# A change to a kernel

A Trainium2 kernel in raw Bass. Each change is traced through the code before it is run; then its result is given, and at the end why.

## The inputs

From the reference program:

~~~python
kernel_name = 'mk_audio_tower_d1_tok_audfeat512_r4_8bbcc0'
~~~

The reference program's inputs, by name, type and shape:

~~~text
x: float32 [8, 750, 128]
L0_tok_WQ: float32 [3, 128, 128]
L0_tok_WK: float32 [3, 128, 128]
L0_tok_WV: float32 [3, 128, 128]
L0_tok_BQ: float32 [128]
L0_tok_BK: float32 [128]
L0_tok_BV: float32 [128]
L0_attn_expand: float32 [128, 544]
L0_attn_project: float32 [256, 128]
L0_attn_position_bias_mult: float32 []
L0_ffn_router_w: float32 [64, 128]
L0_ffn_w1: float32 [512, 128]
L0_ffn_b1: float32 [512]
L0_ffn_w2: float32 [128, 512]
L0_ffn_b2: float32 [128]
~~~

## The kernel

This version passes the check below. Parts that the changes do not touch are left out, as marked.

~~~python
from contextlib import ExitStack
import concourse.bass as bass
from concourse import mybir
F32 = mybir.dt.float32
BF16 = mybir.dt.bfloat16
U32 = mybir.dt.uint32
ALU = mybir.AluOpType
ACT = mybir.ActivationFunctionType
AX = mybir.AxisListType
P = 128
B, LX = 8, 750
TAPS = 3
L = LX - TAPS + 1
NT = -(-L // P)
LP = NT * P
REST = L - (NT - 1) * P
HALF = L // 2
NH, DH = 8, 16
GH = 4
NG = NH // GH
KS = 6 * DH
KM = KS + 2
STEPS = NG * 2 * NT
LAG = 9
# ... lines 25 to 30 left out
QT = NT // 2
QL = QT * P
# ... lines 33 to 38 left out
def rows(t):
    return P if t < NT - 1 else REST
# ... lines 41 to 47 stand in the diff
        return ctx.enter_context(nc.psum_tensor(name, shape, dt))
    def sem(name):
        return ctx.enter_context(nc.semaphore(name))
# ... lines 51 to 60 left out
    parts = {n: sb("parts_" + n, [P, 3, LP], BF16) for n in "qk"}
# ... lines 62 to 72 left out
    ps_pv = psum("ps_pv", [P, 512], F32)
# ... lines 74 to 105 left out
    mx_turned = sem("b_mx_turned")
    mx_copied = sem("b_mx_copied")
# ... lines 108 to 115 stand in the diff
        return 4 * n - 2 + ("q", "k", "v0", "v1").index(which) + 1
    def bank_of(n, i):
        if n == 0:
            return ps_a[:, i, :] if i < 5 else ps_pv
# ... lines 120 to 124 left out
    def replicate_q(eng, n, u, t):
        eng.dma_start(q_rep[DH * t:DH * (t + 1), n % 2, u, :, :],
                      parts["q"][:, Q_PART[t], QL * u:QL * (u + 1)]).then_inc(q_rep_done[u], 16)
    def replicate_k(eng, n, g, t):
        eng.dma_start(k_rep[DH * t:DH * (t + 1), n % 2, GH * g:GH * (g + 1), :],
                      parts["k"][GH * DH * g:GH * DH * (g + 1), K_PART[t], :]).then_inc(k_rep_done[g], 16)
    def probs_step(it, s):
        cb, cs = (it, s - LAG) if s >= LAG else (it - 1, s + STEPS - LAG)
# ... lines 133 to 138 left out
    def _(sp):
# ... lines 140 to 176 left out
        for it in range(B):
# ... lines 178 to 209 left out
    def _(pool):
# ... lines 211 to 222 left out
        def first_third(i):
            w, cols, _ = first_piece(i)
            pool.wait_ge(p_mid, i + 1)
            pool.tensor_tensor(parts[w][:, 2, cols], qk_e[:, "qk".index(w), cols], parts[w][:, 1, cols], ALU.subtract).then_inc(p_split, 1)
# ... lines 227 to 244 left out
        for it in range(B):
# ... lines 246 to 285 left out
    def _(act):
# ... lines 287 to 295 left out
        def first_high(i):
            w, cols, _ = first_piece(i)
            act.wait_ge(z_copied, i + 1)
            act.copy(parts[w][:, 0, cols], qk_z[:, "qk".index(w), cols]).then_inc(p_hi, 1)
        def first_middle(i):
            w, cols, _ = first_piece(i)
# ... lines 302 to 385 left out
        for it in range(B + 1):
            if it in (1, B - 2):
                ahead["bias_exp"](act, it // (B - 2))
            for s in range(STEPS):
                c = probs_step(it, s)
                for j in range(GH):
                    if c and (it < B or j % 2 == 0):
                        cb, cs = c
# ... lines 394 to 405 left out
    def _(dve):
# ... lines 407 to 422 left out
        def first_residue(i):
            w, cols, _ = first_piece(i)
# ... lines 425 to 427 left out
        def copy_qk(n, i):
# ... lines 429 to 434 left out
            dve.tensor_scalar(qk_z[:, w, cols], bank_of(n, i)[:, 0:HALF], b_col["qk"[w]][:, 0:1], None, ALU.add).then_inc(z_copied, 1)
        def copy_v(n, r):
# ... lines 437 to 440 left out
            dve.tensor_tensor(v_z[:, t].rearrange("p (n d) -> p n d", d=P),
                              bank_of(n, 4 + r)[:, 0:nt * P].rearrange("p (n d) -> p n d", d=P),
                              bv_row[:, :].unsqueeze(1).broadcast_to([P, nt, P]), ALU.add).then_inc(z_copied, 1)
# ... lines 444 to 447 left out
        def elu_v(n, r):
            t, nt = slice(4 * r * P, (4, NT)[r] * P), (4, 2)[r]
            dve.wait_ge(z_negd, passed(n, f"v{r}"))
            if n > 1:
                dve.wait_ge(pv_done, (n - 1) * STEPS)
# ... lines 453 to 466 stand in the diff
            if m > 0:
# ... lines 468 to 473 left out
        def row_max(it, s, c):
# ... lines 475 to 477 left out
            if c < 2:
                col += c * QT
                dve.tensor_reduce(neg_max[0:rows(t), 0, col:col + 1], ps_a[0:rows(t), c, :], AX.X, ALU.max, negate=True).then_inc(sc_max, 1)
# ... lines 481 to 484 left out
        def between(it, s, c):
            n, at = it + 1, (s, c)
            if n < B:
                if at == (0, 0):
                    copy_qk(n, 1)
                if it > 0 and at in ((3, 1), (6, 0)):
                    copy_qk(n, 2 + (s - 3) // 3)
                if at in ((11, 0), (12, 0)):
                    copy_v(n, ((11, 0), (12, 0)).index(at))
                if it > 0 and at == (2, 2):
                    elu_qk(n, "q")
                if it > 0 and at == (10, 0):
                    elu_qk(n, "k")
                if at in ((15, 2), (18, 0)):
                    elu_v(n, ((15, 2), (18, 0)).index(at))
            if at == (21, 1) and n + 1 < B:
                copy_qk(n + 1, 0)
            if at == (1, 0) and it > 0:
                maxima(it - 1, 3)
            if at in ((6, 0), (12, 1), (18, 0)):
                maxima(it, s // 6 - 1)
# ... lines 506 to 512 stand in the diff
                elu_qk(n, "qk"[(s - 9) // 2])
            if it > 1 and at in ((19, 0), (20, 0), (20, 1), (22, 0)):
                part = ((19, 0), (20, 0), (20, 1), (22, 0)).index(at)
                if part == 0:
                    for done in spread_done:
                        dve.wait_ge(done, SPREAD * (it - 1))
                ahead["statistics"](dve, it - 2, plain_wait, part)
            if it == 1 and at == (13, 0):
                ahead["bias_sigmoid"](dve, 0)
            if it == B - 2 and at in ((13, 0), (14, 0), (15, 0)):
                ahead["normalise"](dve, 0, 2 * (s - 13), 2 * (s - 13) + 2)
            if it == B - 1 and at == (3, 1):
                ahead["repeat_weights"](dve)
            if 2 <= it <= 5 and at in ((13, 0), (15, 0)):
                ahead["bias_sigmoid"](dve, 2 * it - 3 + s // 15)
        def last(s):
            if s == 0:
                maxima(B - 1, 3)
            if s in (0, 1):
                ahead["row_max"](dve, first_bank(2 * s), 0, 2 * s)
                ahead["row_max"](dve, first_bank(2 * s + 1), 0, 2 * s + 1)
            if s in (2, 3):
                ahead["row_max"](dve, first_bank(s + 2), 0, s + 2)
            if s == 3:
# ... lines 537 to 544 stand in the diff
                        dve.wait_ge(done, SPREAD * (B - 1))
                ahead["statistics"](dve, B - 2, plain_wait, s - 6)
# ... lines 547 to 554 left out
        for it in range(B):
# ... lines 556 to 562 left out
    def _(pe):
        held = []
        def take(reader, value):
            if held:
                pe.wait_ge(*held.pop())
            held.append((reader, value))
            return ps_misc
# ... lines 570 to 652 left out
        def turn_maxima(mb, k):
            m = mb * QUARTERS + k
            bank = take(mx_copied, m + 1)
# ... lines 656 to 672 left out
        for _ in range(9):
# ... lines 674 to 689 left out
        def apply_group(it, s):
            p = s - LAG - 3
            cb, cs = (it, p) if p >= 0 else (it - 1, p + STEPS)
# ... lines 693 to 741 left out
        def last_step(s, c):
# ... lines 743 to 760 left out
            if s == 5:
                ahead["turn_max"](pe, take(ahead["S"]["y_maxT"], 1), 0)
        for it in range(B):
            for s in range(0, STEPS, 3):
# ... lines 765 to 770 stand in the diff
FFN = 512
# ... lines 772 to 775 left out
def gated_ahead(nc, ctx, hall, expand, project, pos_mult, router_T, w1_T, b1, w2_T, b2):
    def sb(name, shape, dt):
        return ctx.enter_context(nc.sbuf_tensor(name, shape, dt))
    def sem(name):
        return ctx.enter_context(nc.semaphore(name))
    expand_sb = sb("expand_sb", [P, 2 * QK + 2 * E2], F32)
    qk_w = sb("qk_w", [P, 2, 6, QK], F32)
# ... lines 783 to 799 left out
    take_out = sb("take_out", [KS, 2, 2], F32)
# ... lines 801 to 808 left out
    nx2T = sb("nx2T", [P, LP], F32)
# ... lines 810 to 816 stand in the diff
    loaded = sem("g_loaded")
    made = sem("g_made")
    by_term = sem("g_by_term")
# ... lines 820 to 828 stand in the diff
    first_qk = sem("g_first_qk")
    first_z = sem("g_first_z")
    first_split = sem("g_first_split")
    def scale(n, which, t=None):
        return rs_all[:, bass.ds((n * 3 + which) * NT + (t or 0), NT if t is None else 1)]
    def load(sp):
        for dst, src in ((expand_sb[:, :], expand), (project_sb[:, :, :], project.rearrange("(a p) n -> p a n", a=2)),
                         (router_sb[:, :], router_T), (w1_sb[:, :], w1_T), (w2_sb[:, :, :], w2_T.rearrange("(f p) n -> p f n", f=NF)),
                         (b1_col[:, :], b1), (b2_row[:, :], bass.AP(tensor=b2.tensor, offset=0, ap=[[0, P], [1, P]]))):
            sp.dma_start(dst, src).then_inc(loaded, 16)
    def load_mult(sp):
        sp.dma_start(mult_col[:, :], bass.AP(tensor=pos_mult.tensor, offset=0, ap=[[0, P], [1, 1]])).then_inc(mult_loaded, 16)
    def distances(pool):
        count = [0]
        def step(ins):
            count[0] += 1
            ins.then_inc(dist_made, 1)
            pool.wait_ge(dist_made, count[0])
# ... lines 847 to 853 left out
    def constants(pool):
        count = [0]
        def step(ins):
            count[0] += 1
            ins.then_inc(made, 1)
            pool.wait_ge(made, count[0])
        def select(t, op, fill, base, per_partition, per_column):
            step(pool.affine_select(out=t, in_=t, compare_op=op, fill=fill, base=base,
                                    pattern=[[per_column, t.shape[-1]]], channel_multiplier=per_partition))
# ... lines 863 to 871 left out
        step(pool.memset(ones_bf[:, :], 1.0))
        step(pool.memset(take_out[:, :, :], 0.0))
        for n, which, edges in ((0, 0, ((3, -1.0),)), (0, 1, ((5, -1.0),)),
# ... lines 875 to 883 stand in the diff
    def bias_exp(act, k):
# ... lines 885 to 889 left out
    def bias_sigmoid(dve, k):
# ... lines 891 to 893 left out
        else:
            cols = slice(L * (k - 1) // PIECES, L * k // PIECES)
            dve.reciprocal(bias_fac[:, cols], bias_fac[:, cols]).then_inc(biased, 1)
    def repeat_weights(dve):
# ... lines 898 to 903 stand in the diff
                dve.bn_stats(st2[:, t, :], hall[:, bass.ds(n * LP + t * P, P)]).then_inc(S["x_stat"], 1)
        if part in (None, 3):
            wait_apart(dve, S["x_pool"], n * 8 + 8)
            wait_apart(dve, S["x_stat"], n * NT + NT)
            for t in range(NT):
                dve.bn_aggr(mv2[:, t, :], st2[:, t, :]).then_inc(S["x_agg"], 1)
    def start_scales(pool):
        pool.memset(half_neg[:, :], -0.5).then_inc(S["x_pool"], 8)
    def scales(pool, n, wait_apart):
        def step(k, ins):
            ins.then_inc(S["x_pool"], 1)
            wait_apart(pool, S["x_pool"], n * 8 + k + 9)
        r, nmr, r2 = (scale(n, i) for i in range(3))
        wait_apart(pool, S["x_agg"], n * NT + NT)
# ... lines 918 to 925 left out
    def second_norm(pool, n, wait_apart):
        wait_apart(pool, S["x_nx1"], n + 1)
        if not isinstance(n, int) or n > 0:
            wait_apart(pool, S["x_turned"], n)
        pool.tensor_tensor(nx2[:, :, :], nx1[:, :, :], scale(n, 2).unsqueeze(2).broadcast_to([P, NT, P]),
                           ALU.mult).then_inc(S["x_nx2"], 1)
    def normalise(dve, n, lo=0, hi=NT):
        dve.wait_ge(S["x_pool"], n * 8 + 12)
        if not isinstance(n, int) or n > 0:
            dve.wait_ge(S["x_hn"], n)
# ... lines 936 to 938 left out
        if hi == NT:
            last.then_inc(S["x_nx1"], 1)
    def turn_first(pe, take, half):
        if half == 0:
            pe.wait_ge(made, N_MADE)
            pe.wait_ge(S["x_nx2"], 1)
        bank = take(first_copied, 1) if half == 0 else take(S["x_nx2T"], 1)
        for t in range(4 * half, (4, NT)[half]):
            last = pe.transpose(bank[:, (t - 4 * half) * P:(t - 4 * half + 1) * P], nx2[:, t, :], ident[:, :])
        last.then_inc(S["x_turned"] if half else first_turned, 1)
    def turned_first(act, bank, half):
        act.wait_ge(S["x_turned"] if half else first_turned, 1)
        lo, hi = 4 * half * P, (4, NT)[half] * P
        act.copy(nx2T[:, lo:hi], bank[:, 0:hi - lo]).then_inc(S["x_nx2T"] if half else first_copied, 1)
    def qk_first(pe, take, i):
# ... lines 954 to 960 stand in the diff
    def z_first(act, bank, i):
        act.wait_ge(first_qk, i + 1)
        act.copy(left_a[:, i // 2, HALF * (i % 2):HALF * (i % 2) + HALF], bank[0:KS, 0:HALF]).then_inc(first_z, 1)
    def split_first(pool, j):
# ... lines 965 to 971 stand in the diff
        step(2, pool.tensor_tensor(left_a[:, j, :], left_a[:, j, :], parts, ALU.add))
        step(3, pool.tensor_copy(part_b[:, j, :], left_a[:, j, :]))
# ... lines 974 to 985 stand in the diff
                                 start=False, stop=True)
        last.then_inc(S["y_sc"], 1)
    def row_max(dve, o, n, t):
        if n == 0 and t == 0:
            dve.wait_ge(made, N_MADE)
# ... lines 991 to 998 left out
    def turn_max(pe, o, n):
        pe.wait_ge(S["y_split"], n + 1)
        pe.transpose(o[:, 0:P // 2].bitcast(BF16), nmax_parts[:, :], ident_bf[:, :]).then_inc(S["y_turned_max"], 1)
    def turned_max(act, o, n):
        act.wait_ge(S["y_turned_max"], n + 1)
        if n > 0:
            act.wait_ge(S["y_rows"], n * 16)
# ... lines 1006 to 1012 stand in the diff
    return dict(
        expand_sb=expand_sb, by_term=by_term, biased=biased, bias_exp=bias_exp,
        bias_sigmoid=bias_sigmoid, repeat_weights=repeat_weights, qk_w=qk_w, project_sb=project_sb,
# ... lines 1016 to 1018 left out
        bias_fac=bias_fac, take_out=take_out, half_neg=half_neg, mv2=mv2, st2=st2, rs=rs, nx1=nx1,
        nx2=nx2, hn=hn, loaded=loaded, made=made, S=S, N_MADE=N_MADE, load=load, load_mult=load_mult, distances=distances,
        constants=constants, statistics=statistics, scales=scales, start_scales=start_scales,
# ... lines 1022 to 1028 stand in the diff
    items = []
    def add(yes, unit, *named):
        items.extend((name, unit, i, banks) for name, i, banks in named if yes)
    scores = [("scores", t, 1 if P * (t + 1) <= 512 else 2) for t in range(NT)]
    scores_T = [("scores_T", k, 1 if L - P * k <= 512 else 2) for k in range(NT)]
    if it == 0:
# ... lines 1035 to 1041 stand in the diff
    add(w, it - 2, ("ffn2", 2, 1))
    add(z, it - 1, ("turn3", 0, 2))
    add(x, it + 1, ("turn2", 0, 2))
    add(it > 0 and y, it, *scores[3:NT])
# ... lines 1046 to 1059 stand in the diff
    return items
def places():
    at, bank = {}, 0
    for it in range(-1, B + 2):
        for name, unit, i, banks in order_of(it):
            if bank + banks > 8:
                bank = 0
            at[name, unit, i] = (bank, banks)
# ... lines 1068 to 1075 stand in the diff
        return ctx.enter_context(nc.semaphore(name))
    by_term, expand_sb, qk_w, project_sb, router_sb = (G[n] for n in "by_term expand_sb qk_w project_sb router_sb".split())
    w1_sb, w2_sb, b1_col, b2_row = (G[n] for n in "w1_sb w2_sb b1_col b2_row".split())
    ident, ident_bf, mask_q, mask_k = (G[n] for n in "ident ident_bf mask_q mask_k".split())
    before_bf, ones_bf, expert, take_out = (G[n] for n in "before_bf ones_bf expert take_out".split())
# ... lines 1081 to 1086 stand in the diff
    localT = sb("localT", [P, LP], F32)
    p_off = [sum(LP - P * j for j in range(k)) for k in range(NT + 1)]
# ... lines 1089 to 1119 left out
    table = sb("table", [P, 2], F32)
    banks = ctx.enter_context(nc.psum_tensor("banks", [P, 8, 512], F32))
# ... lines 1122 to 1128 stand in the diff
        "z_topf", "z_is", "z_d", "z_e", "z_sum", "z_p1", "z_p2", "z_w", "z_chosen", "z_weights", "z_ranked", "z_rank",
        "z_kept", "z_place", "z_gate", "z_f1", "z_hid", "z_f2", "z_yb", "z_yg", "z_out", "z_stored")} | G["S"]
    block = ctx.enter_context(nc.Block())
# ... lines 1132 to 1136 left out
    def halves(name, n, i=0):
        return pair(name, n, i)[:, :, 0:HALF]
    def in_two(ap):
        return ap.rearrange("p (a l) -> p a l", a=2)
    @block.sync
    def _(sp):
        def store(n):
            sp.wait_ge(S["z_out"], n + 1)
            sp.dma_start(out[n, 0:(NT - 1) * P, :].rearrange("(t p) c -> p t c", p=P), y_out[:, 0:NT - 1, :]).then_inc(S["z_stored"], 16)
            sp.dma_start(out[n, (NT - 1) * P:L, :], y_out[0:REST, NT - 1, :]).then_inc(S["z_stored"], 16)
        def store_last(n):
            sp.wait_ge(S["z_out"], n + 4)
            sp.dma_start(out[n, 0:4 * P, :].rearrange("(t p) c -> p t c", p=P), y_out[:, 0:4, :]).then_inc(S["z_stored"], 16)
            sp.wait_ge(S["z_out"], n + 5)
# ... lines 1151 to 1164 stand in the diff
    def _(pool):
        def inverse_root(n):
# ... lines 1167 to 1178 left out
        def weights(n):
            pool.wait_ge(S["z_p1"], n + 1)
            pool.tensor_tensor(prob_2[:, :], lg_e[:, :, NE], prob_1[:, :], ALU.mult).then_inc(S["z_p2"], 1)
            pool.tensor_tensor(is_1[:, :, :], is_1[:, :, :], prob_1[:, :].unsqueeze(2).broadcast_to([P, NT, NE]),
                               ALU.mult).then_inc(S["z_w"], 1)
            pool.wait_ge(S["z_p2"], n + 1)
            pool.tensor_tensor(is_2[:, :, :], is_2[:, :, :], prob_2[:, :].unsqueeze(2).broadcast_to([P, NT, NE]),
                               ALU.mult).then_inc(S["z_w"], 1)
# ... lines 1187 to 1198 left out
        for it in range(B + 2):
# ... lines 1200 to 1215 left out
    def _(act):
# ... lines 1217 to 1234 left out
        def turned_3(n):
            act.wait_ge(S["z_turned"], n + 1)
            act.copy(nx3T[:, :], flat("turn3", n)[:, 0:LP]).then_inc(S["z_nx3T"], 1)
        def hidden(n, f):
# ... lines 1239 to 1245 left out
            else:
                act.activation(in_two(hid[:, f, 0:L]), halves("ffn1", n, f), ACT.Gelu, bias=b1_col[:, f:f + 1]).then_inc(S["z_hid"], 1)
        def turned_2(n):
            act.wait_ge(S["x_turned"], n + 1)
            act.copy(nx2T[:, :], flat("turn2", n)[:, 0:LP]).then_inc(S["x_nx2T"], 1)
        def exponential(n, k):
            w = L - P * k
            act.wait_ge(S["y_st"], n * NT + k + 1)
            act.activation(p_raw[0:rows(k), p_off[k]:p_off[k] + w], flat("scores_T", n, k)[0:rows(k), 0:w], ACT.Exp,
                           scale=QK ** -0.5).then_inc(S["y_raw"], 1)
        def router_exp(n):
            act.wait_ge(S["z_d"], n * 2 + 2)
# ... lines 1258 to 1269 stand in the diff
        for k in range(NT):
# ... lines 1271 to 1275 left out
            values(0, j)
# ... lines 1277 to 1287 stand in the diff
                local(it, 0)
# ... lines 1289 to 1306 left out
                act.activation(table[:, 1:2], table[:, 0:1], ACT.Exp)
# ... lines 1308 to 1327 stand in the diff
        dve.memset(vals[:, :, P:P + 1], 1.0).then_inc(setup, 1)
        dve.memset(carry[:, :, :], 0.0).then_inc(setup, 1)
        dve.memset(localT[:, L:LP], 0.0).then_inc(setup, 1)
        dve.memset(hid[:, 0:2, L:LP], 0.0).then_inc(setup, 1)
        dve.memset(hid[:, 2:NF, L:LP], 0.0).then_inc(setup, 1)
        dve.wait_ge(setup, N_SETUP)
        dve.wait_ge(made, G["N_MADE"])
# ... lines 1335 to 1343 left out
        def scale_3(n):
            dve.wait_ge(S["z_r"], n + 1)
            dve.scalar_tensor_tensor(rs["znmr"][:, :], mv3[:, :, 0], -1.0, rs["zr"][:, :], ALU.mult, ALU.mult).then_inc(S["z_nmr"], 1)
# ... lines 1347 to 1415 left out
        def ranks(n):
            dve.wait_ge(S["z_ranked"], n + 1)
            r = flat("ranks", n)
            dve.tensor_tensor(rank[:, :, :], r[:, 0:NT * NE].rearrange("p (t e) -> p t e", e=NE),
                              carry[:, 0, :].unsqueeze(1).broadcast_to([P, NT, NE]), ALU.add).then_inc(S["z_rank"], 1)
# ... lines 1421 to 1425 left out
        def probabilities(n):
# ... lines 1427 to 1431 left out
            dve.reciprocal(prob_1[:, :], sum_e[:, :]).then_inc(S["z_p1"], 1)
        def gates(n):
            dve.wait_ge(S["z_weights"], n + 1)
            dve.wait_ge(S["z_rank"], n * 3 + 3)
            dve.scalar_tensor_tensor(kept[:, :, :], rank[:, :, :], float(CAP), is_1[:, :, :], ALU.is_lt, ALU.mult).then_inc(S["z_kept"], 1)
# ... lines 1437 to 1440 left out
        def weigh(n, k):
            w = L - P * k
# ... lines 1443 to 1456 stand in the diff
            dve.reciprocal(inv[:, :].rearrange("p (a t) -> p a t", a=2), o[:, :, :, P]).then_inc(S["y_inv"], 1)
            dve.wait_ge(S["y_inv"], n + 1)
            for a in range(2):
                last = dve.tensor_tensor(att[:, 3 * a:3 * a + 3, :], o[:, a, :, 0:P],
                                         inv[:, 3 * a:3 * a + 3].unsqueeze(2).broadcast_to([P, 3, P]), ALU.mult)
            last.then_inc(S["y_norm"], 1)
        def sum_2(n):
            dve.wait_ge(S["y_proj"], n + 1)
            dve.wait_ge(S["x_hn"], n + 1)
# ... lines 1466 to 1469 left out
        for it in range(-1, B + 2):
# ... lines 1471 to 1474 left out
            if it == 0:
                for k in range(NT):
                    weigh(it, k)
                for j in range(2):
# ... lines 1479 to 1490 stand in the diff
                local(it, 0)
# ... lines 1492 to 1510 left out
                places_kept(B - 1)
# ... lines 1512 to 1517 stand in the diff
                for done in spread_done:
                    dve.wait_ge(done, SPREAD * B)
                G["statistics"](dve, B - 1, plain_wait)
            if 0 <= it < B - 2:
# ... lines 1522 to 1537 stand in the diff
                sum_2(it)
        gates_last(B - 1)
        for j in range(len(PARTS)):
            result_last(B - 1, j)
# ... lines 1542 to 1548 stand in the diff
            first, k = AT[name, n, i]
            for b in range(first, first + k):
                if b in tenants:
                    pe.wait_ge(*tenants[b])
                tenants[b] = (S[reader], value)
            return flat(name, n, i)
        def pieces(lo, hi):
            return [(a, min(b, hi)) for a, b in ((lo, 512), (512, 1024)) if a < min(b, hi)] if lo < 512 else [(lo, hi)]
        def turn(o, src):
            for t in range(NT):
                last = pe.transpose(o[:, t * P:(t + 1) * P], src[:, t, :], ident[:, :])
            return last
        def turn_2(n):
# ... lines 1562 to 1573 stand in the diff
            o = take("local", n, j, "x_localT", n * 2 + j + 1)
            for a in range(2):
                c = 2 * QK + a * E2
                last = pe.matmul(o[:, 512 * a:512 * a + HALF], expand_sb[:, c:c + P], nx2T[:, j * HALF:(j + 1) * HALF],
                                 start=True, stop=True)
            last.then_inc(S["x_loc"], 1)
        def values(n, j):
# ... lines 1581 to 1587 left out
            last.then_inc(S["x_val"], 1)
        def scores(n, t):
            G["scores"](pe, take("scores", n, t, "y_max", n * NT + t + 1), n, t)
        def turn_max(n):
            G["turn_max"](pe, take("turn_max", n, 0, "y_maxT", n + 1), n)
        def scores_T(n, k):
            o = take("scores_T", n, k, "y_raw", n * NT + k + 1)
            if k == 0:
                pe.wait_ge(S["y_rows"], n * 16 + 16)
            if n == 0 and k == 4:
                pe.wait_ge(o_inv, 4 * B)
# ... lines 1599 to 1614 stand in the diff
                    q = p_off[k] + P * (t - k)
                    last = pe.matmul(o[:, c:c + P + 1], p_T[0:rows(k), q:q + P], vals[0:rows(k), k, :],
                                     start=(k == 0), stop=(k == t))
            last.then_inc(S["y_att"], 1)
# ... lines 1619 to 1622 left out
        def project(n):
            o = take("project", n, 0, "y_h2", n + 1)
            pe.wait_ge(S["x_localT"], n * 2 + 2)
# ... lines 1626 to 1678 left out
            values(0, j)
# ... lines 1680 to 1688 stand in the diff
            x, y, z, w = 0 < it + 1 < B, 0 <= it < B, 0 <= it - 1 < B, 0 <= it - 2 < B
# ... lines 1690 to 1709 left out
            if y:
                turn_max(it)
# ... lines 1712 to 1717 stand in the diff
                ranks(it - 1)
# ... lines 1719 to 1722 left out
                ffn2(it - 1, 0)
# ... lines 1724 to 1736 stand in the diff
            if y:
                turn_att(it)
                project(it)
def build(nc, x, wq, wk, wv, bq, bk, bv, expand, project, pos_mult, router_T, w1_T, b1, w2_T, b2, out):
    with ExitStack() as whole:
        hall = whole.enter_context(nc.sbuf_tensor("hall", [P, B * LP], F32))
        out_n = whole.enter_context(nc.sbuf_tensor("out_n", [P, NG, BLOCKS, DH], F32))
# ... lines 1744 to 1749 stand in the diff
            sp.wait_ge(o_done, cb * 4 + 2 * g + 2)
            for j in range(GH):
                for c in range(P // 32):
# ... lines 1753 to 1758 stand in the diff
            if u == 0 and cb > 0:
                pool.wait_ge(spread_done[i // 2], SPREAD * cb)
# ... lines 1761 to 1772 stand in the diff
    from concourse.bass_utils import run_bass_kernel_spmd
# ... lines 1774 to 1797 left out
~~~

## The check

Each version is built for the chip and then run in the instruction-level simulator with its race detector on. The run must end, and the outputs must be finite and agree with the reference within bounds. A version can fail by a data race, a semaphore race, a deadlock, NaN or inf, wrong values, a read of memory that it has not written, or a refusal by the build. The simulator fills memory that was never written with NaN and refuses most reads of bytes that still belong to an earlier tile. The race detector takes semaphore waits and drains, with what follows from them, as order. Queue order serves between TensorE's matmuls and transposes, except in the row-tile case below; on another engine it does not order a compute instruction's write after an earlier compute instruction's read, whatever the distance. It also counts as data races, when nothing orders them, two engines on one PSUM bank and 32-partition quadrant, reads included; two matmuls from different row tiles of one tiling mode into one bank and quadrant; and two Pool instructions in which different Q7 cores both read or both write the same 16 partitions, the cores being counted from each operand's start partition. A wait on an engine's compute instruction covers its earlier compute instructions. Most reads of SBUF or PSUM bytes last written under another tensor's name are refused, padding included.

## Change 1, to the kernel above

~~~diff
--- before.py
+++ after.py
@@ -41,7 +41,7 @@
 def plain_wait(eng, sem, value):
     eng.wait_ge(sem, value)
 def token_attention(nc, ctx, outputs_of, ahead, x, wq, wk, wv, bq, bk, bv):
-    hall, out_r, inv_sum, o_inv, o_done, spread_done, weigh_outputs, spread = outputs_of
+    hall, out_r, inv_sum, o_inv, o_done, pv_done, pv_copied, turn_outputs, spread_done, weigh_outputs, spread = outputs_of
     def sb(name, shape, dt):
         return ctx.enter_context(nc.sbuf_tensor(name, shape, dt))
     def psum(name, shape, dt):
@@ -108,8 +108,6 @@
     mx_rows = sem("b_mx_rows")
     st_full = sem("c_st_full")
     p_ready = sem("c_p_ready")
-    pv_done = sem("c_pv_done")
-    pv_copied = sem("c_pv_copied")
     block = ctx.enter_context(nc.Block())
     PADDED = 5
     def passed(n, which):
@@ -453,14 +451,6 @@
             dve.tensor_tensor(v_hat[:, n % 2, 4 * r * NH:(4 * r + nt) * NH, 0:DH],
                               v_z[:, t].rearrange("p (n d) -> p n d", d=DH),
                               v_e[:, t].rearrange("p (n d) -> p n d", d=DH), ALU.max).then_inc(v_ready, 1)
-        def outputs(cb, i):
-            k = cb * 4 + i
-            dve.wait_ge(pv_done, cb * STEPS + NT * i + NT)
-            if k > 1:
-                dve.wait_ge(o_done, k - 1)
-            dve.transpose(out_r[:, k % 2, :], ps_pv[:, 0:QL]).then_inc(pv_copied, 1)
-            dve.wait_ge(pv_copied, k + 1)
-            dve.reciprocal(inv_sum[:, k % 2, :], out_r[:, k % 2, :].rearrange("p (b d) -> p b d", d=32)[:, :, DH]).then_inc(o_inv, 1)
         def maxima(mb, k):
             m, w = mb * QUARTERS + k, GH * QT
             dve.wait_ge(sc_max, mb * 72 + 18 * k + 18)
@@ -506,7 +496,7 @@
             if at in ((16, 0), (23, 1), (5, 1), (11, 0)):
                 i = ((16, 0), (23, 1), (5, 1), (11, 0)).index(at)
                 if i < 2 or it > 0:
-                    outputs(it - i // 2, i)
+                    turn_outputs(dve, ps_pv, it - i // 2, i)
             if it == 0 and at in ((9, 0), (10, 0)):
                 elu_v(0, s - 9)
             if it == 0 and at in ((9, 2), (11, 1)):
@@ -537,8 +527,8 @@
                 ahead["maxima"](dve, 0)
             if s == 4:
                 ahead["normalise"](dve, 1)
-            if s in (5, 11):
-                outputs(B - 1, 2 + (5, 11).index(s))
+            if s == 5:
+                turn_outputs(dve, ps_pv, B - 1, 2)
             if s in (6, 7, 8, 9):
                 if s == 6:
                     for done in spread_done:
@@ -765,6 +755,7 @@
                 three_steps(it, s)
         for s in range(11):
             last_step(s, probs_step(B, s))
+    return ps_pv
 QK = 16
 E2 = 256
 NE, CAP = 64, 128
@@ -810,7 +801,9 @@
     part_a = sb("part_a", [KS, 2, L], BF16)
     left_a = sb("left_a", [KS, 2, L], F32)
     part_b = sb("part_b", [KS, 2, L], BF16)
-    qk_rep = sb("qk_rep", [KM, 2, LP], BF16)
+    qk_rep = sb("qk_rep", [KM, 2, 2, LP], BF16)
+    qk_w3 = sb("qk_w3", [P, 2, 3, QK], F32)
+    take_3 = sb("take_3", [KS, 2], F32)
     nmax = sb("nmax", [P, NT], F32)
     nmax_parts = sb("nmax_parts", [P, P], BF16)
     nmax_T = sb("nmax_T", [2 * NT, P], BF16)
@@ -820,9 +813,9 @@
     biased = sem("g_biased")
     mult_loaded = sem("g_mult_loaded")
     dist_made = sem("g_dist_made")
-    N_MADE = 24
+    N_MADE = 32
     N_DIST = 5
-    S = {n: sem("g_" + n) for n in ("x_stat", "x_agg", "x_pool", "x_nx1", "x_nx2", "x_hn", "x_turned", "x_nx2T", "x_rep",
+    S = {n: sem("g_" + n) for n in ("x_stat", "x_agg", "x_pool", "x_nx1", "x_nx2", "x_hn", "x_turned", "x_nx2T", "x_rep", "x_spread",
                                      "y_sc", "y_max", "y_hi", "y_split", "y_turned_max", "y_maxT", "y_rows")}
     first_turned = sem("g_first_turned")
     first_copied = sem("g_first_copied")
@@ -875,9 +868,14 @@
                                 (1, 0, ((1, -1.0), (3, 0.0), (4, -1.0), (5, 0.0))), (1, 1, ((2, -1.0), (3, 0.0)))):
             for term, fill in edges:
                 select(take_out[:, n, which:which + 1], ALU.is_ge, fill, term * QK - 1, -1, 0)
+        step(pool.memset(take_3[:, :], 0.0))
+        for which, edges in ((0, ((0, -1.0), (3, 0.0), (4, -1.0))), (1, ((2, -1.0), (3, 0.0), (5, -1.0)))):
+            for term, fill in edges:
+                select(take_3[:, which:which + 1], ALU.is_ge, fill, term * QK - 1, -1, 0)
         step(pool.iota(expert_i[:, :], pattern=[[1, NE]], base=0, channel_multiplier=0))
         step(pool.tensor_copy(expert[:, :], expert_i[:, :]))
-        step(pool.memset(qk_rep[KS:KM, 1, :], 1.0))
+        for i in range(2):
+            step(pool.memset(qk_rep[KS:KM, i, 1, :], 1.0))
         step(pool.memset(nmax[:, :], 0.0))
         step(pool.memset(nmax_parts[:, :], 0.0))
         assert count[0] == N_MADE
@@ -898,6 +896,7 @@
         dve.wait_ge(loaded, 16 * 7)
         for j in range(2):
             dve.tensor_copy(qk_w[:, j, :, :], expand_sb[:, QK * j:QK * j + QK].unsqueeze(1).broadcast_to([P, 6, QK])).then_inc(by_term, 1)
+            dve.tensor_copy(qk_w3[:, j, :, :], expand_sb[:, QK * j:QK * j + QK].unsqueeze(1).broadcast_to([P, 3, QK])).then_inc(by_term, 1)
     def statistics(dve, n, wait_apart, part=None):
         for t in range(NT):
             if part in (None, t // 2):
@@ -954,7 +953,7 @@
         j, h = i // 2, i % 2
         bank = take(first_z, i + 1)
         if i == 0:
-            pe.wait_ge(by_term, 2)
+            pe.wait_ge(by_term, 4)
             pe.wait_ge(S["x_nx2T"], 1)
         pe.matmul(bank[0:KS, 0:HALF], qk_w[:, j, :, :].rearrange("p a c -> p (a c)"), nx2T[:, h * HALF:(h + 1) * HALF],
                   start=True, stop=True).then_inc(first_qk, 1)
@@ -965,7 +964,7 @@
         def step(k, ins):
             ins.then_inc(first_split, 1)
             pool.wait_ge(first_split, 5 * j + k + 1)
-        parts = qk_rep[0:KS, j, 0:L]
+        parts = qk_rep[0:KS, 0, j, 0:L]
         pool.wait_ge(first_z, 2 * j + 2)
         step(0, pool.tensor_copy(part_a[:, j, :], left_a[:, j, :]))
         step(1, pool.tensor_scalar(parts, part_a[:, j, :], take_out[:, j, 0:1], None, ALU.mult))
@@ -974,12 +973,14 @@
         step(4, pool.tensor_scalar(parts, part_b[:, j, :], take_out[:, j, 1:2], None, ALU.mult))
         pool.tensor_tensor(parts, left_a[:, j, :], parts, ALU.add).then_inc(S["x_rep"], 1)
     def scores(pe, o, n, t):
-        if t == 0:
-            pe.wait_ge(S["x_rep"], n * 2 + 2)
+        if t == 0 and n == 0:
+            pe.wait_ge(S["x_rep"], 2)
+        elif t == 0:
+            pe.wait_ge(S["x_spread"], 80 * n)
         w = min(P * (t + 1), L)
         for a, b in [(0, w)] if w <= 512 else [(0, 512), (512, w)]:
             diag = b == w
-            last = pe.matmul(o[0:rows(t), a:b], qk_rep[0:KS, 0, t * P:t * P + rows(t)], qk_rep[0:KS, 1, a:b],
+            last = pe.matmul(o[0:rows(t), a:b], qk_rep[0:KS, n % 2, 0, t * P:t * P + rows(t)], qk_rep[0:KS, n % 2, 1, a:b],
                              start=True, stop=not diag)
             if diag:
                 last = pe.matmul(o[0:rows(t), t * P:w], ident_bf[0:rows(t), 0:rows(t)], mask_q[0:rows(t), 0:rows(t)],
@@ -1006,7 +1007,7 @@
         act.copy(nmax_T[:, :], o[0:2 * NT, 0:P // 2].bitcast(BF16)).then_inc(S["y_maxT"], 1)
     def rows_of_max(sp, n):
         sp.wait_ge(S["y_maxT"], n + 1)
-        sp.dma_start(qk_rep[KS:KM, 0, :], nmax_T[:, :]).then_inc(S["y_rows"], 16)
+        sp.dma_start(qk_rep[KS:KM, n % 2, 0, :], nmax_T[:, :]).then_inc(S["y_rows"], 16)
     def residual(pool, n):
         pool.tensor_tensor(hn[:, n % 2, :, :], nx1[:, :, :], hall[:, bass.ds(n * LP, LP)].rearrange("p (t c) -> p t c", c=P),
                            ALU.add).then_inc(S["x_hn"], 1)
@@ -1022,7 +1023,7 @@
         second_norm=second_norm, normalise=normalise, residual=residual, nx2T=nx2T, part_a=part_a, left_a=left_a,
         part_b=part_b, qk_rep=qk_rep, turn_first=turn_first, turned_first=turned_first, qk_first=qk_first,
         z_first=z_first, split_first=split_first, scores=scores, row_max=row_max, maxima=maxima,
-        turn_max=turn_max, turned_max=turned_max, rows_of_max=rows_of_max)
+        turn_max=turn_max, turned_max=turned_max, rows_of_max=rows_of_max, qk_w3=qk_w3, take_3=take_3)
 PARTS = ((0, 2), (2, 4), (4, 6))
 def order_of(it):
     x, y, z, w = 0 < it + 1 < B, 0 <= it < B, 0 <= it - 1 < B, 0 <= it - 2 < B
@@ -1035,7 +1036,7 @@
         add(y, it, *scores_T, ("values", 0, 2), ("values", 1, 1), ("local", 0, 2), ("local", 1, 2))
         add(x, it + 1, ("turn2", 0, 2))
         add(y, it, ("attend", 0, 2))
-        add(x, it + 1, ("qk", 0, 2), ("qk", 1, 2))
+        add(x, it + 1, ("qk", 0, 2))
         add(y, it, ("turn_att", 0, 2), ("project", 0, 2))
         return items
     add(it > 0 and y, it, ("local", 0, 2), ("values", 0, 2), ("values", 1, 1), *scores[0:3], ("local", 1, 2))
@@ -1046,14 +1047,13 @@
     add(z, it - 1, ("logits", 0, 1), ("ffn1", 0, 2), ("ffn1", 1, 2))
     add(it > 0 and y, it, ("turn_max", 0, 1))
     add(z, it - 1, ("ffn1", 2, 2), ("ffn1", 3, 2))
+    add(x, it + 1, ("qk", 0, 2))
     add(y, it, scores_T[0])
     add(z, it - 1, ("ranks", 0, 1))
     add(y, it, *scores_T[1:3])
     add(z, it - 1, ("ffn2", 0, 1))
     add(y, it, *scores_T[3:5])
-    add(x, it + 1, ("qk", 0, 2))
     add(y, it, scores_T[5])
-    add(x, it + 1, ("qk", 1, 2))
     add(y, it, ("attend", 0, 2))
     add(z, it - 1, ("ffn2", 1, 1))
     add(y, it, ("turn_att", 0, 2), ("project", 0, 2))
@@ -1068,8 +1068,8 @@
             bank = (bank + banks) % 8
     return at
 AT = places()
-def gated_units(nc, ctx, G, outputs_of, out):
-    hall, _, _, o_inv, _, spread_done, weigh_outputs, spread = outputs_of
+def gated_units(nc, ctx, G, outputs_of, ps_pv, out):
+    hall, _, _, o_inv, _, _, _, turn_outputs, spread_done, weigh_outputs, spread = outputs_of
     def sb(name, shape, dt):
         return ctx.enter_context(nc.sbuf_tensor(name, shape, dt))
     def sem(name):
@@ -1081,6 +1081,7 @@
     bias_fac, biased, rs, half_neg = (G[n] for n in "bias_fac biased rs half_neg".split())
     nx2, hn, loaded, made = (G[n] for n in "nx2 hn loaded made".split())
     nx2T, part_a, left_a, part_b, qk_rep = (G[n] for n in "nx2T part_a left_a part_b qk_rep".split())
+    qk_w3, take_3 = (G[n] for n in "qk_w3 take_3".split())
     gel = sb("gel", [P, NT, P], F32)
     vals = sb("vals", [P, NT, P + 1], F32)
     gel_l = sb("gel_l", [P, 2, HALF], F32)
@@ -1122,7 +1123,7 @@
     setup = sem("g_setup")
     N_SETUP = 12
     S = {n: sem("g_" + n) for n in (
-        "x_qk", "x_part_a", "x_left", "x_part_b", "x_val", "x_gel", "x_vals", "x_loc", "x_gel_l", "x_localT",
+        "x_qk", "x_part_a", "x_left", "x_part_b", "x_last", "x_val", "x_gel", "x_vals", "x_loc", "x_gel_l", "x_localT",
         "y_st", "y_raw", "y_p", "y_att",
         "y_inv", "y_norm", "y_turned", "y_attT", "y_proj", "y_h2",
         "z_stat", "z_agg", "z_var", "z_r", "z_nmr", "z_nx3_act", "z_nx3_dve", "z_turned", "z_nx3T", "z_logit", "z_lg", "z_top", "z_topi",
@@ -1151,14 +1152,29 @@
             sp.dma_start(out[n, 4 * P:5 * P, :], y_out[:, 4, :]).then_inc(S["z_stored"], 16)
             sp.wait_ge(S["z_out"], n + 6)
             sp.dma_start(out[n, 5 * P:L, :], y_out[0:REST, 5, :]).then_inc(S["z_stored"], 16)
+        def spread_qk(n):
+            def move(j, at, src):
+                sp.dma_start(qk_rep[at:at + src.shape[0], n % 2, j, 0:L], src).then_inc(S["x_spread"], 16)
+            if n > 1:
+                sp.wait_ge(S["y_st"], (n - 1) * NT)
+            sp.wait_ge(S["x_part_a"], n)
+            move(0, 0, part_a[0:3 * QK, 0, :])
+            move(1, 5 * QK, part_a[5 * QK:6 * QK, 0, :])
+            sp.wait_ge(S["x_last"], n)
+            move(0, 3 * QK, part_a[0:3 * QK, 1, :])
+            move(1, 0, part_a[3 * QK:6 * QK, 1, :])
+            move(1, 3 * QK, part_a[3 * QK:5 * QK, 1, :])
         for it in range(B + 1):
             if it >= 2:
                 store(it - 2)
+            if 0 < it < B:
+                G["rows_of_max"](sp, it)
             if it == 0:
                 spread(sp, B - 1, 0)
+            if it + 1 < B:
+                spread_qk(it + 1)
+            if it == 0:
                 spread(sp, B - 1, 1)
-            elif it < B:
-                G["rows_of_max"](sp, it)
         store_last(B - 1)
         sp.wait_ge(S["z_stored"], 32 * (B - 1) + 48)
     @block.gpsimd
@@ -1258,12 +1274,14 @@
             if n > 0:
                 act.wait_ge(S["z_p2"], n)
             act.activation(lg_e[:, :, :], lg_d[:, :, :], ACT.Exp).then_inc(S["z_e"], 1)
-        def high(n, j):
-            act.wait_ge(S["x_qk"], n * 2 + j - 1)
-            act.copy(in_two(part_a[:, j, :]), halves("qk", n, j)[0:KS]).then_inc(S["x_part_a"], 1)
-        def middle(n, j):
-            act.wait_ge(S["x_left"], n * 2 + j - 1)
-            act.copy(part_b[:, j, :], left_a[:, j, :]).then_inc(S["x_part_b"], 1)
+        def high(n):
+            act.wait_ge(S["x_qk"], n)
+            if n > 1:
+                act.wait_ge(S["x_spread"], 80 * (n - 1))
+            act.copy(in_two(part_a[:, 0, :]), halves("qk", n)[0:KS]).then_inc(S["x_part_a"], 1)
+        def middle(n):
+            act.wait_ge(S["x_left"], n)
+            act.copy(part_b[:, 0, :], left_a[:, 0, :]).then_inc(S["x_part_b"], 1)
         def turned_att(n):
             act.wait_ge(S["y_turned"], n + 1)
             act.copy(attT[:, :], flat("turn_att", n)[:, 0:LP]).then_inc(S["y_attT"], 1)
@@ -1277,11 +1295,9 @@
         for j in range(2):
             local(0, j)
         turned_2(1)
-        for j in range(2):
-            high(1, j)
+        high(1)
+        middle(1)
         turned_att(0)
-        for j in range(2):
-            middle(1, j)
         for it in range(1, B + 1):
             x, y, z = 0 < it + 1 < B, 0 <= it < B, 0 <= it - 1 < B
             if y:
@@ -1308,20 +1324,19 @@
             if y:
                 for k in range(NT):
                     exponential(it, k)
-            if x:
-                high(it + 1, 0)
-                high(it + 1, 1)
+                    if x and k == 0:
+                        high(it + 1)
+                    if x and k == 3:
+                        middle(it + 1)
             if z:
                 router_exp(it - 1)
             if y:
                 act.activation(table[:, 1:2], table[:, 0:1], ACT.Gelu)
-            if x:
-                middle(it + 1, 0)
-                middle(it + 1, 1)
             if y:
                 turned_att(it)
     @block.vector
     def _(dve):
+        turn_outputs(dve, ps_pv, B - 1, 3)
         dve.memset(table[:, :], 0.0).then_inc(setup, 1)
         for k in range(NT):
             dve.memset(p_T[:, p_off[k + 1] - (LP - L):p_off[k + 1]], 1.0).then_inc(setup, 1)
@@ -1443,14 +1458,14 @@
             dve.wait_ge(S["y_raw"], n * NT + k + 1)
             dve.tensor_tensor(p_T[0:rows(k), p_off[k]:p_off[k] + w], p_raw[0:rows(k), p_off[k]:p_off[k] + w],
                               bias_fac[0:rows(k), 0:w], ALU.mult).then_inc(S["y_p"], 1)
-        def left(n, j):
-            dve.wait_ge(S["x_part_a"], n * 2 + j - 1)
-            dve.scalar_tensor_tensor(in_two(left_a[:, j, :]), in_two(part_a[:, j, :]), take_out[:, j, 0:1], halves("qk", n, j)[0:KS],
+        def left(n):
+            dve.wait_ge(S["x_part_a"], n)
+            dve.scalar_tensor_tensor(in_two(left_a[:, 0, :]), in_two(part_a[:, 0, :]), take_3[:, 0:1], halves("qk", n)[0:KS],
                                      ALU.mult, ALU.add).then_inc(S["x_left"], 1)
-        def rest(n, j):
-            dve.wait_ge(S["x_part_b"], n * 2 + j - 1)
-            dve.scalar_tensor_tensor(qk_rep[0:KS, j, 0:L], part_b[:, j, :], take_out[:, j, 1:2], left_a[:, j, :],
-                                     ALU.mult, ALU.add).then_inc(S["x_rep"], 1)
+        def rest(n):
+            dve.wait_ge(S["x_part_b"], n)
+            dve.scalar_tensor_tensor(part_a[:, 1, :], part_b[:, 0, :], take_3[:, 1:2], left_a[:, 0, :],
+                                     ALU.mult, ALU.add).then_inc(S["x_last"], 1)
         def attended(n):
             dve.wait_ge(S["y_att"], n + 1)
             o = pair("attend", n)[:, :, 0:3 * (P + 1)].rearrange("p a (t c) -> p a t c", c=P + 1)
@@ -1479,12 +1494,10 @@
                     values(it, j)
                 for j in range(2):
                     local(it, j)
+                left(it + 1)
+                rest(it + 1)
+                attended(it)
                 G["normalise"](dve, it + 2)
-                attended(it)
-                for j in range(2):
-                    left(it + 1, j)
-                for j in range(2):
-                    rest(it + 1, j)
                 sum_2(it)
                 continue
             if y:
@@ -1512,6 +1525,10 @@
             if y:
                 for k in range(NT):
                     weigh(it, k)
+                    if x and k == 0:
+                        left(it + 1)
+                    if x and k == 4:
+                        rest(it + 1)
             if z and it < B:
                 transform(it - 1, 0)
             if it == 2:
@@ -1522,16 +1539,10 @@
                 G["normalise"](dve, it + 2)
             if z:
                 probabilities(it - 1)
-            if x:
-                left(it + 1, 0)
-                left(it + 1, 1)
             if y:
                 attended(it)
             if z and it < B:
                 transform(it - 1, 1)
-            if x:
-                rest(it + 1, 0)
-                rest(it + 1, 1)
             if z and it < B:
                 gates(it - 1)
             if y:
@@ -1542,7 +1553,7 @@
     @block.tensor
     def _(pe):
         pe.wait_ge(loaded, 16 * 7)
-        pe.wait_ge(by_term, 2)
+        pe.wait_ge(by_term, 4)
         pe.wait_ge(made, G["N_MADE"])
         tenants = {}
         def take(name, n, i, reader, value):
@@ -1562,12 +1573,11 @@
             o = take("turn2", n, 0, "x_nx2T", n + 1)
             pe.wait_ge(S["x_nx2"], n + 1)
             turn(o, nx2).then_inc(S["x_turned"], 1)
-        def qk(n, j):
-            o = take("qk", n, j, "x_left", n * 2 + j - 1)
-            if j == 0:
-                pe.wait_ge(S["x_nx2T"], n + 1)
+        def qk(n):
+            o = take("qk", n, 0, "x_left", n)
+            pe.wait_ge(S["x_nx2T"], n + 1)
             for h in range(2):
-                last = pe.matmul(o[0:KS, 512 * h:512 * h + HALF], qk_w[:, j, :, :].rearrange("p a c -> p (a c)"),
+                last = pe.matmul(o[0:KS, 512 * h:512 * h + HALF], qk_w3[:, :, :, :].rearrange("p j a c -> p (j a c)"),
                                  nx2T[:, h * HALF:(h + 1) * HALF], start=True, stop=True)
             last.then_inc(S["x_qk"], 1)
         def local(n, j):
@@ -1599,16 +1609,18 @@
             w = L - P * k
             for a, b in pieces(0, w):
                 diag = a == 0
-                last = pe.matmul(o[0:rows(k), a:b], qk_rep[0:KM, 1, k * P:k * P + rows(k)], qk_rep[0:KM, 0, k * P + a:k * P + b],
+                last = pe.matmul(o[0:rows(k), a:b], qk_rep[0:KM, n % 2, 1, k * P:k * P + rows(k)], qk_rep[0:KM, n % 2, 0, k * P + a:k * P + b],
                                  start=True, stop=not diag)
                 if diag:
                     last = pe.matmul(o[0:rows(k), 0:rows(k)], ident_bf[0:rows(k), 0:rows(k)], mask_k[0:rows(k), 0:rows(k)],
                                      start=False, stop=True)
             last.then_inc(S["y_st"], 1)
-        def attend(n):
+        def attend(n, between=None):
             o = take("attend", n, 0, "y_norm", n + 1)
             pe.wait_ge(S["x_vals"], n * 2 + 2)
             for t in range(NT):
+                if between and t == 3:
+                    between()
                 pe.wait_ge(S["y_p"], n * NT + t + 1)
                 c = 512 * (t // 3) + (P + 1) * (t % 3)
                 for k in range(t + 1):
@@ -1680,9 +1692,7 @@
         for j in range(2):
             local(0, j)
         turn_2(1)
-        attend(0)
-        for j in range(2):
-            qk(1, j)
+        attend(0, lambda: qk(1))
         turn_att(0)
         project(0)
         for it in range(1, B + 2):
@@ -1712,6 +1722,8 @@
             if z:
                 ffn1(it - 1, 2)
                 ffn1(it - 1, 3)
+            if x:
+                qk(it + 1)
             if y:
                 scores_T(it, 0)
             if z:
@@ -1724,13 +1736,8 @@
             if y:
                 scores_T(it, 3)
                 scores_T(it, 4)
-            if x:
-                qk(it + 1, 0)
             if y:
                 scores_T(it, 5)
-            if x:
-                qk(it + 1, 1)
-            if y:
                 attend(it)
             if z:
                 ffn2(it - 1, 1)
@@ -1744,6 +1751,8 @@
         out_r = whole.enter_context(nc.sbuf_tensor("out_r", [P, 2, QL], F32))
         inv_sum = whole.enter_context(nc.sbuf_tensor("inv_sum", [P, 2, QL // 32], F32))
         o_inv = whole.enter_context(nc.semaphore("c_o_inv"))
+        pv_done = whole.enter_context(nc.semaphore("c_pv_done"))
+        pv_copied = whole.enter_context(nc.semaphore("c_pv_copied"))
         o_done = whole.enter_context(nc.semaphore("c_o_done"))
         spread_done = [whole.enter_context(nc.semaphore(f"h_spread_done{g}")) for g in range(NG)]
         def spread(sp, cb, g):
@@ -1753,6 +1762,14 @@
                     dst = hall[32 * c:32 * c + 32, cb * LP:(cb + 1) * LP].rearrange("p (t c) -> p t c", c=P)
                     sp.dma_start(dst[:, :, GH * DH * g + DH * j:GH * DH * g + DH * j + DH],
                                  out_n[32 * j:32 * j + 32, g, c:BLOCKS:P // 32, :]).then_inc(spread_done[g], 16)
+        def turn_outputs(dve, bank, cb, i):
+            k = cb * 4 + i
+            dve.wait_ge(pv_done, cb * STEPS + NT * i + NT)
+            if k > 1:
+                dve.wait_ge(o_done, k - 1)
+            dve.transpose(out_r[:, k % 2, :], bank[:, 0:QL]).then_inc(pv_copied, 1)
+            dve.wait_ge(pv_copied, k + 1)
+            dve.reciprocal(inv_sum[:, k % 2, :], out_r[:, k % 2, :].rearrange("p (b d) -> p b d", d=32)[:, :, DH]).then_inc(o_inv, 1)
         def weigh_outputs(pool, cb, i):
             k, u = cb * 4 + i, i % 2
             pool.wait_ge(o_inv, k + 1)
@@ -1761,12 +1778,12 @@
             nb = QL // 32
             pool.tensor_tensor(out_n[:, i // 2, nb * u:nb * u + nb, :], out_r[:, k % 2, :].rearrange("p (b d) -> p b d", d=32)[:, :, 0:DH],
                                inv_sum[:, k % 2, :].unsqueeze(2).broadcast_to([P, nb, DH]), ALU.mult).then_inc(o_done, 1)
-        outputs_of = (hall, out_r, inv_sum, o_inv, o_done, spread_done, weigh_outputs, spread)
+        outputs_of = (hall, out_r, inv_sum, o_inv, o_done, pv_done, pv_copied, turn_outputs, spread_done, weigh_outputs, spread)
         ahead = gated_ahead(nc, whole, hall, expand, project, pos_mult, router_T, w1_T, b1, w2_T, b2)
         with ExitStack() as ctx:
-            token_attention(nc, ctx, outputs_of, ahead, x, wq, wk, wv, bq, bk, bv)
+            ps_pv = token_attention(nc, ctx, outputs_of, ahead, x, wq, wk, wv, bq, bk, bv)
         with ExitStack() as ctx:
-            gated_units(nc, ctx, ahead, outputs_of, out)
+            gated_units(nc, ctx, ahead, outputs_of, ps_pv, out)
 def kernel(**inputs):
     import numpy as np
     import concourse.bacc as bacc
~~~

### Trace

1. Hunks in order.
- `pv_done`, `pv_copied`, `turn_outputs` become shared; `ps_pv` is returned. The last call, (B-1, 3), moves to the start of the second block's Vector program.
- `qk_rep` gains a buffer index; `qk_w3`, `take_3`, `x_spread` and `x_last` are new; `N_MADE` goes 24→32 and `by_term` 2→4.
- `scores`, `scores_T`, `rows_of_max` and `split_first` index the buffer.
- `order_of` has one `qk` per unit, placed earlier.
- SP gets `spread_qk`. `high`, `middle`, `left`, `rest` and `qk` run once per unit. `attend` gets a callback.

2. Counts. The new Pool steps are one memset of `take_3`, three plus three selects, and one more memset of ones: 8, and 24+8=32. `repeat_weights` does two copies for each of two j, giving 4, and both printed PE waits ask for 4. `qk_w3[:, j]` is [P,3,16], fed by a broadcast of the same shape.

3. Is `take_3` right? The select keeps where 16·term-1-p ≥ 0, so it fills from row 16·term on. Column 0 is -1 for rows 0-47, 0 for 48-63, -1 for 64-95. Column 1 is 0 for 0-31, -1 for 32-47, 0 for 48-79, -1 for 80-95.
The matmul with `qk_w3` gives three copies of q in rows 0-47 and three of k in rows 48-95. `part_a[:, 0]` holds hi everywhere. `left` gives q-hi three times, then k, k-hi, k-hi. `rest` gives qmid, qmid, qlow, khi, kmid, klow in `part_a[:, 1]`.

4. Does the spread rebuild the six terms? q side: rows 0-47 hi,hi,hi; rows 48-95 mid,mid,low. k side: rows 0-47 hi,mid,low from `part_a[3 * QK:6 * QK, 1]`; rows 48-79 hi,mid; rows 80-95 hi from slot 0. The products are hh, hm, hl, mh, mm, lh. That equals what the `take_out` masks give for unit 0. Values agree.

5. Are all bytes of the second buffer written? Rows 0-95, columns 0-749, come from five moves. Rows 96-97 of slot 1 come from the memset over i, and of slot 0 from `rows_of_max(n)`. Both score functions stop at column 750. The reads at n=1 are covered by `x_spread` ≥ 80, `y_rows` ≥ 32 and `made`.

6. Can a write overtake a reader of `qk_rep`? `spread_qk(2)` writes buffer 0 after `y_st` ≥ 6, the end of unit 0's `scores_T`; unit 7 waits for 36, which ends unit 5. Earlier `scores` on PE are covered by the same wait. `rows_of_max(n)` follows `y_maxT`, which follows `turn_max(n)` on PE, after `scores_T(n-2)`. Closed.

7. Semaphore sharing among five DMAs. The Trainium skill's DMA page warns that increments of a later transfer may fill an earlier count. The total for unit n is 80n, and no move of unit n+1 is issued before `x_part_a` ≥ n+1, which needs `high(n+1)`, which waits `x_spread` ≥ 80n. Waits occur only at full multiples of 80, so none can be met early.

8. Reuse of the work buffers. `high(n)` overwrites slot 0 after 80(n-1). The last three of those moves followed `x_last` ≥ n-1, so `left(n-1)` and `rest(n-1)` are complete. `left(n)` waits on that `high`, which also covers its own engine's earlier read of `left_a` by `rest`. `middle(n)` and `rest(n)` hang on the same chain. At n=1 the earlier user is the Pool split; `x_rep` ≥ 2 on PE before `scores(0)` precedes `x_qk`.

9. Is there a bank conflict on `qk`? ACT reads it in `high`; DVE reads it in `left` after `x_part_a`, and the next tenant waits `x_left`. In unit 0's iteration the banks run: scores_T 0-1, 2-3, 4, 5, 6, 7; values 0-1, 2; local 3-4, 5-6; turn2 0-1; attend 2-3; qk 4-5. The callback in `attend` therefore touches other banks than its groups, and its take order matches `order_of`.

10. Iteration 1, starting at bank 2: ffn1 2 at 3-4, ffn1 3 at 5-6, qk 0-1, scores_T0 2-3, ranks 4, scores_T1 5-6, scores_T2 7, ffn2 at 0. The ffn2 take waits `x_left` ≥ 2. DVE reaches `left(2)` after `weigh(1,0)`, which needs `exponential(1,0)` and `scores_T(1,0)`, already issued on PE. `high(2)` sits after that exponential on ACT. No cycle. Attend takes 4-5 from ranks. DVE's `ranks` call is not printed, but no printed line from the weigh loop on holds it, so it precedes `attended`.

11. SP order. At it=0: spread 0, `spread_qk(1)`, spread 1. `x_last` ≥ 1 comes from DVE's it=0 and does not need spread 1; the printed wait for `SPREAD * B` is under `if it == 2:`. At it=1 `rows_of_max(1)` precedes `spread_qk(2)`, so `scores_T(1,0)` is released before `qk(2)`'s results are awaited. At it=2 `store(0)` stands ahead of `rows_of_max(2)`, in the old order.

12. The moved `turn_outputs` is the doubtful piece: DVE reads `ps_pv` while the second block names that memory `banks`. Could PE have written there? The wait is `pe.wait_ge(o_inv, 4 * B)` at n=0, k=4, before `scores_T(0,4)` writes bank 6. `ps_pv`'s position is not printed; six banks of `ps_a` followed by `ps_pv` would put it in bank 6, and the wait's place fits that. `o_inv` reaches 32 only after the reciprocal, which waits `pv_copied` ≥ 32. So the bytes are still last written as `ps_pv` when read.

13. Can that call hang? `pv_done` must reach 7·24+24=192, all from PE's first-block steps. `o_done` ≥ 30 needs Pool's job 29. Job 31's Pool call is not printed; `weigh_outputs` is handed to the second block. Only a call in the first block plus a closing barrier would hang, and nothing printed shows that.

14. Legality and space. `rest` writes bf16 in SBUF, with all operands starting at partition 0. DMAs may start at partition 80. Growth is 3072+384+8=3464 bytes per partition; the total cannot be formed from the printed lines.

15. Weighing: no fault was found. The riskiest access is DVE's late read of `ps_pv`, closed by `pe.wait_ge(o_inv, 4 * B)`. What remains is the unseen Pool call and the space total. The forecast is that the version passes.

Verdict before the run: it passes the check (chance of passing: 80 in 100).

### Result

The version passed the check. It also gave the right result on a Trainium2 chip.

## Why change 1 passed

A near version read memory that it had not written, or went out of bounds:

~~~text
RuntimeError: Attempt to read data for psum tensor banks (id: 4) accessed memory that's potentially conflicting with
  - ps_pv (line 48, 
~~~

From that version to this one:

~~~diff
--- before.py
+++ after.py
@@ -756,4 +756,5 @@
         for s in range(11):
             last_step(s, probs_step(B, s))
+    return ps_pv
 QK = 16
 E2 = 256
@@ -1068,5 +1069,5 @@
     return at
 AT = places()
-def gated_units(nc, ctx, G, outputs_of, out):
+def gated_units(nc, ctx, G, outputs_of, ps_pv, out):
     hall, _, _, o_inv, _, _, _, turn_outputs, spread_done, weigh_outputs, spread = outputs_of
     def sb(name, shape, dt):
@@ -1336,5 +1337,5 @@
     @block.vector
     def _(dve):
-        turn_outputs(dve, banks[:, 6, :], B - 1, 3)
+        turn_outputs(dve, ps_pv, B - 1, 3)
         dve.memset(table[:, :], 0.0).then_inc(setup, 1)
         for k in range(NT):
@@ -1781,7 +1782,7 @@
         ahead = gated_ahead(nc, whole, hall, expand, project, pos_mult, router_T, w1_T, b1, w2_T, b2)
         with ExitStack() as ctx:
-            token_attention(nc, ctx, outputs_of, ahead, x, wq, wk, wv, bq, bk, bv)
+            ps_pv = token_attention(nc, ctx, outputs_of, ahead, x, wq, wk, wv, bq, bk, bv)
         with ExitStack() as ctx:
-            gated_units(nc, ctx, ahead, outputs_of, out)
+            gated_units(nc, ctx, ahead, outputs_of, ps_pv, out)
 def kernel(**inputs):
     import numpy as np
~~~

The easiest place to break is the Vector engine's late read of the last attention outputs, moved to the head of the second block: `turn_outputs(dve, ps_pv, B - 1, 3)`. By then the same PSUM bytes also belong to `banks`.

The near version passed `banks[:, 6, :]`. The first block had last written that data under the name `ps_pv`, and the simulator refused a read through `banks` as "potentially conflicting with" `ps_pv`. The deciding rule is the check's own: most reads of bytes last written under another tensor's name are refused. Returning `ps_pv` from `token_attention` and handing it to `gated_units` keeps the writer's name on the read.

The bytes must also survive until that read. In the second block bank 6 first goes to `scores_T` with k=4 of unit 0. In front of that write stands `pe.wait_ge(o_inv, 4 * B)`, which is 32. The 32nd `o_inv` increment comes from the reciprocal of job 31, issued after `dve.wait_ge(pv_copied, k + 1)`, so the transpose out of PSUM is over.

The new operand route holds too. `spread_qk` is awaited at full multiples of 80, its next moves need `high` after that same wait, and the doubled `qk_rep` is rewritten only after `y_st` reaches 6(n-1).

The trace in hindsight. The forecast was right. Step 12 decided it: it asked under which name the bytes were last written and closed the overwrite with the `o_inv` wait of 32. The near version's message confirms the naming half.

Step 10 is false in "Attend takes 4-5 from ranks": in iteration 1 `ranks` holds bank 4 only, and bank 5 comes from `scores_T` with k=1 (banks 5-6). That tenant's reader is `y_raw`, so the conclusion stands.

Step 5 gives the wrong column counts: `L = LX - TAPS + 1` is 748, so the five moves write columns 0-747 and both score functions stop at column 748. Writes and reads share that bound, so its conclusion stands.

Step 12 inferred the bank of `ps_pv` from unprinted lines; the message confirms an overlap between bank 6 of `banks` and `ps_pv`. Steps 10 and 13 rested on the unprinted DVE `ranks` call and Pool call, and step 14 left the space total open. The result settles these: it built, did not hang and fitted.

To carry over. When a read of PSUM data is moved into a block where the same bytes carry a new tensor name, check that the read still uses the writer's name and that the first write under the new name waits for that read to finish.
